# A change to a kernel

A Trainium2 kernel in raw Bass. Each change is traced through the code before it is run; then its result is given, and at the end why.

## The kernel

This version passes the check below. Parts that the changes do not touch are left out, as marked.

~~~python
from contextlib import ExitStack
import numpy as np
import concourse.bass as bass
from concourse import mybir
F32 = mybir.dt.float32
BF16 = mybir.dt.bfloat16
I32 = mybir.dt.int32
U32 = mybir.dt.uint32
ALU = mybir.AluOpType
ACT = mybir.ActivationFunctionType
AX = mybir.AxisListType
P = 128
HEADS = 16
HEAD_DIM = 16
PAIRS = HEAD_DIM // 2
# ... lines 16 to 18 left out
GROUP = 4
TERMS = [(0, 0), (0, 1), (0, 2), (1, 0), (1, 1), (2, 0)]
TROWS = len(TERMS) * HEAD_DIM
MROWS = 3
class Seq:
    def __init__(self, c, q=None):
        self.c, self.q = c, q
        self.index = c if q is None else 2 * q + c
        self.parity = c % 2
    def plus(self, n):
        return Seq(self.c + n, self.q)
class Signal:
    def __init__(self, sem, per, primed=0):
        self.sem, self.per, self.primed = sem, per, primed
    def due(self, s, n):
        return s.q is not None or s.c * self.per + n > 0
    def at(self, s, n):
        value = s.c * self.per + n + self.primed
        assert value > 0, "nothing to wait for, or prime it"
        return value if s.q is None else s.index * self.per + (n + self.primed)
def tower(nc, x, weight, w_qk, w_v, w_o, w_gate, w_exp, rope, ident, identb, mask, tables, out):
    B, S, _ = out.shape
    DEPTH, D = weight.shape
    C = D // P
    T = S // P
    E = w_gate.shape[2]
    G = HEADS // GROUP
# ... lines 46 to 49 left out
    RT = 8
# ... lines 51 to 59 left out
    N1, N2 = len(U1), len(U2)
# ... lines 61 to 65 left out
    YB = (2, 3)
    with ExitStack() as ctx:
        def sb(name, shape, dt=F32):
            return ctx.enter_context(nc.sbuf_tensor(name, shape, dt))
        def signal(name, per, primed=0):
            return Signal(ctx.enter_context(nc.semaphore(name)), per, primed)
        wqk = sb("wqk", [P, C, 4, P])
        wv = sb("wv", [P, C, D])
        wo = sb("wo", [P, C, D])
# ... lines 75 to 77 left out
        idf = sb("idf", [P, P])
# ... lines 79 to 81 left out
        before = sb("before", [P, 2, P], BF16)
# ... lines 83 to 91 left out
        xn = sb("xn", [P, T, D])
        xnT = sb("xnT", [P, C, S])
        turn = sb("turn", [P, 4, S])
        qk = sb("qk", [P, 2, 2, S])
        parts = sb("parts", [P, 3, 2, 2, S], BF16)
        qs = [sb(f"qs{p}", [TROWS + MROWS, HEADS, S], BF16) for p in range(2)]
        ks = [sb(f"ks{p}", [TROWS + MROWS, HEADS, S], BF16) for p in range(2)]
        VN = T * HEADS * 2 * HEAD_DIM
        vbuf = sb("vbuf", [P, max(2 * VN, RT * W)])
        vaug = [vbuf[:, p * VN:(p + 1) * VN].rearrange("p (i h d) -> p i h d", i=T, h=HEADS)
                for p in range(2)]
        negm = sb("negm", [P, 2, T, GROUP])
        mrest = sb("mrest", [P, 2, T, GROUP])
        mparts = sb("mparts", [P, 2, T, MROWS, GROUP], BF16)
# ... lines 106 to 115 stand in the diff
        xr = sb("xr", [P, T, W])
        xn2 = xr[:, :, 0:D]
# ... lines 118 to 123 left out
        tw = turn[0:1, :, 0:NT * E]
        tn = qk[0:1, 0, :, :].rearrange("p a s -> p (a s)")[:, 0:8 * NT].rearrange("p (a n) -> p a n", n=NT)
# ... lines 126 to 132 stand in the diff
        consts = signal("front_consts", 0)
        consts2 = signal("later_consts", 0)
# ... lines 135 to 144 left out
        xt_rdy = signal("xT_ready", C)
        qk_ps = signal("qk_in_psum", 4)
        v_ps = signal("v_in_psum", 2)
        v_rdy = signal("v_ready", 2)
        turned = signal("rope_products", 8)
        roped = signal("rope_sums", 4)
        high = signal("high_parts", 2)
        less = signal("rests", 2)
        middle = signal("middle_parts", 2)
        low = signal("low_parts", 2)
        stacked = signal("stacked", 16 * 4 * len(TERMS))
# ... lines 156 to 159 left out
        mt_ps = signal("maxT_in_psum", G)
        mt_rdy = signal("maxT_ready", G)
        m_in = [signal(f"max_rows_in{p}", 16 * G // 2) for p in range(2)]
        s2_ps = signal("scoresT_in_psum", A2)
        exped = signal("exp_done", A2)
# ... lines 165 to 174 stand in the diff
        xn2_rdy = signal("xn2_ready", T)
        x2_ps = signal("x2T_in_psum", C)
        x2_rdy = signal("x2T_ready", C)
        g_ps = signal("gates_in_psum", 1, 1)
# ... lines 179 to 181 left out
        r_step = signal("route_step", 6, 1)
# ... lines 183 to 191 left out
        y_ps = signal("y_in_psum", RT, 2)
        y_rdy = signal("y_ready", RT, 2)
        y_out = [signal(f"y{u}_scattered", 16) for u in range(RT)]
        waited = signal("waited", 0)
# ... lines 196 to 212 left out
            return probs[:, k % RING, 0:n * w].rearrange("p (h w) -> p h w", w=w)
        def value(sig, rd, n):
# ... lines 215 to 220 stand in the diff
        def tile_no(rd, u):
            return rd[0] * RT + u if rd[1] is None else rd[1] * RT + (rd[0] * RT + u)
        def later_tiles(engine, tile):
# ... lines 224 to 228 left out
        def misc(m):
            return MB + m % 2
        @block.sync
        def _(sp):
            sp.dma_start(ids_all[:, 0:B, :], x).then_inc(ids_in.sem, 16)
            for dst, src in ((idf, ident), (wqk, w_qk), (trig, rope), (wv, w_v)):
                sp.dma_start(dst[:], src).then_inc(consts.sem, 16)
            for dst, src in ((idb, identb), (causal, mask[0]), (rank, mask[1]),
                             (before, tables[0]), (cnt, tables[1]), (tok, tables[2]), (tab, tables[3]), (wg, w_gate)):
# ... lines 238 to 257 stand in the diff
                sp.wait_ge(rows_in.sem, rows_in.at(f, 16 * T))
                sp.dma_start(res[f.parity][:, :, :], emb[f.parity][:, :, :]).then_inc(res_in.sem, 16)
# ... lines 260 to 287 stand in the diff
                    sp.wait_ge(routed.sem, routed.at(b, 16 * T))
                    sp.sem_inc(xr_free.sem, 1)
            schedule(sp, start, body, lambda s: None)
            def load(rd, u):
                row = sp.value_load(tiles[0:1, 0, bass.ds(tile_no(rd, u), 1)], min_val=0, max_val=E * CAP)
                if rd != (0, None):
                    sp.wait_ge(y_out[u].sem, value(y_out[u], rd, 0))
                sp.dma_start(xin[:, u, :], routed_rows[bass.ds(row, P), :]).then_inc(tile_in[u].sem, 16)
            sp.wait_ge(ta_step.sem, N_TA)
# ... lines 297 to 302 stand in the diff
                    sp.dma_start(routed_rows[E * CAP:E * CAP + P, :], pad).then_inc(padded.sem, 16)
                if n == NA - 3:
                    sp.wait_ge(tb_step.sem, 2)
                    for e in range(E // 2):
                        pad_rows(sp, e)
                load((n // RT, None), n % RT)
            sp.wait_ge(routed.sem, B * routed.per)
            sp.wait_ge(padded.sem, 16 * (E + 1))
            sp.wait_ge(tb_step.sem, N_TB)
            later_tiles(sp, load)
            for u in range(RT):
                sp.wait_ge(y_out[u].sem, NT // RT * 16)
        @block.gpsimd
        def _(pool):
# ... lines 317 to 338 left out
            def rope_sum(f, t, eo):
                pool.wait_ge(turned.sem, turned.at(f, 4 * t + eo + 3))
                if t == 0:
                    if low.due(f, 0):
                        pool.wait_ge(low.sem, low.at(f, 0))
                nc.gpsimd.tensor_tensor(qk[:, t, eo, :], turn[:, 2 * eo, :], turn[:, 2 * eo + 1, :],
                                        ALU.add if eo else ALU.subtract).then_inc(roped.sem, 1)
# ... lines 346 to 361 left out
            def base_tile(k, i):
                pool.wait_ge(xn2_rdy.sem, xn2_rdy.at(k, i + 1))
                nc.gpsimd.tensor_tensor(xr[:, i, D:2 * D], h2[:, i, :], xn2[:, i, :],
                                        ALU.add).then_inc(base.sem, 1)
            def route(k, i):
                if i == 0:
                    pool.wait_ge(p_rdy.sem, p_rdy.at(k, 1))
                    pool.wait_ge(base.sem, base.at(k, T))
                    pool.sem_inc(waited.sem, 1)
                nc.gpsimd.indirect_dma_start(
                    out=routed_rows, in_=xr[:, i, :], in_offset=None,
                    out_offset=bass.IndirectOffsetOnAxis(ap=pos[:, 1, i:i + 1].bitcast(U32), axis=0),
                    bounds_check=E * CAP - 1, oob_is_err=False).then_inc(routed.sem, 16)
            def start(s):
                f, n = s.plus(1), s.plus(2)
                for m in (f, n):
# ... lines 378 to 386 stand in the diff
                    mask_unit(s, t // N2, t % N2)
                    if not last:
# ... lines 389 to 392 left out
                            gather(n, t - 1)
                        if t in (6, 7):
# ... lines 395 to 416 stand in the diff
                nc.gpsimd.indirect_dma_start(
                    out=out_rows, in_=y[:, u, :], in_offset=None,
                    out_offset=bass.IndirectOffsetOnAxis(ap=xin[:, u, 2 * D:2 * D + 1].bitcast(U32), axis=0),
                    bounds_check=B * S - 1, oob_is_err=False).then_inc(y_out[u].sem, 16)
# ... lines 421 to 434 left out
        def _(act):
            def copy(dst, src, done):
                nc.scalar.activation(dst, src, ACT.Copy).then_inc(done.sem, 1)
            def xT(n, c):
# ... lines 439 to 452 stand in the diff
                    act.wait_ge(stacked.sem, stacked.at(f, 0))
                copy(parts[:, 0, t, :, :], qk[:, t, :, :], high)
            def middle_part(f, t):
                act.wait_ge(less.sem, less.at(f, t + 1))
                copy(parts[:, 1, t, :, :], qk[:, t, :, :], middle)
            def max_row(s, g, bank):
                act.wait_ge(mt_ps.sem, mt_ps.at(s, g + 1))
                used = m_in[g % 2]
                if used.due(s, 16 * (g // 2)):
                    act.wait_ge(used.sem, used.at(s, 16 * (g // 2)))
                copy(mrow[:, g % 2, :], ps[0:MROWS * GROUP, bank, 0:S // 2].bitcast(BF16), mt_rdy)
            def exp_unit(s, g, k):
# ... lines 465 to 469 left out
                if pv_done.due(s, last_use):
                    act.wait_ge(pv_done.sem, pv_done.at(s, last_use))
                nc.scalar.activation(probs[:, n % RING, 0:w], ps[:, S2B + n % 2, 0:w], ACT.Exp,
# ... lines 473 to 492 stand in the diff
                xT(f, 1)
                act.wait_ge(s_init.sem, N_INIT)
                for t in range(2):
# ... lines 496 to 501 stand in the diff
                xT(n, 0)
                xT(n, 1)
            def body(s, first, last):
                f, n = s.plus(1), s.plus(2)
                for t in range(A2):
                    g, k = t // N2, t % N2
                    exp_unit(s, g, k)
                    if k == 3 and not (first and g == 0):
                        out_T(s if g else s.plus(-1), (g - 1) % G)
                    if k == 5 and g < G - 1:
                        max_row(s, g + 1, misc((2, 8, 13)[g]))
                    if not last:
                        if t == 8:
# ... lines 515 to 535 stand in the diff
                copy(xinT[:, u % 2, :, :].rearrange("p c n -> p (c n)"), ps[:, u % 2, 0:D], xi_rdy)
            def tiles_T(a, b):
                for n in range(a, b):
                    tile_T((n // RT, None), n % RT)
            def end(s):
# ... lines 541 to 551 stand in the diff
                act.wait_ge(tb_step.sem, 2)
                for x_ in range(E // 2):
                    pad_rows(act, E // 2 + x_)
                    tiles_T(13 + x_, 14 + x_)
# ... lines 556 to 559 left out
        def _(dve):
            for p in range(2):
                nc.vector.memset(vaug[p], 1.0).then_inc(s_init.sem, 1)
            for sig in (n_step[1], r_step, h2_rdy, y_rdy):
                dve.sem_inc(sig.sem, sig.primed)
# ... lines 565 to 612 left out
            def products(f, t, x_):
                dve.wait_ge(qk_ps.sem, qk_ps.at(f, 2 * t + x_ + 1))
                if roped.due(f, 2 * t):
                    dve.wait_ge(roped.sem, roped.at(f, 2 * t))
                for eo in range(2):
                    nc.vector.tensor_tensor(turn[:, 2 * eo + x_, :], ps[:, misc(4 * t + x_), :],
                                            trig[:, (eo + x_) % 2, :], ALU.mult).then_inc(turned.sem, 1)
# ... lines 620 to 627 left out
            def split_max(s, g):
                dve.wait_ge(s1_max.sem, s1_max.at(s, (g + 1) * N1))
# ... lines 630 to 634 left out
                nc.vector.tensor_tensor(r, m, q[:, :, 0, :], ALU.subtract).then_inc(m_step.sem, 1)
                dve.wait_ge(m_step.sem, m_step.at(s, 3 * g + 2))
# ... lines 637 to 657 stand in the diff
                dve.wait_ge(res_in.sem, res_in.at(k, 16))
# ... lines 659 to 665 stand in the diff
            def choose(s):
                k = s.plus(-1)
                dve.wait_ge(g_ps.sem, g_ps.at(k, 1))
                sc = ps[:, misc(18), 0:T * E].rearrange("p (i e) -> p i e", e=E)
# ... lines 670 to 683 left out
            def positions(s):
# ... lines 685 to 689 left out
                bank = misc(18)
# ... lines 691 to 697 left out
                nc.vector.tensor_tensor(slot[:, 1, :, :], slot[:, 0, :, :], onehot[:, :, :], ALU.mult)\
                    .then_inc(r_step.sem, 1)
                dve.wait_ge(r_step.sem, r_step.at(k, 5))
                nc.vector.tensor_reduce(pos[:, 0, :], slot[:, 1, :, :], AX.X, ALU.add).then_inc(r_step.sem, 1)
                dve.wait_ge(r_step.sem, r_step.at(k, 6))
# ... lines 703 to 706 left out
            def start(s):
                f, n = s.plus(1), s.plus(2)
                for piece in range(11):
                    front_norm(f, piece)
                dve.wait_ge(consts.sem, 16 * N_CONST)
# ... lines 712 to 717 stand in the diff
                                            ALU.subtract).then_inc(less.sem, 1)
                for t in range(2):
                    dve.wait_ge(middle.sem, middle.at(f, t + 1))
                    nc.vector.tensor_tensor(parts[:, 2, t, :, :], qk[:, t, :, :], parts[:, 1, t, :, :],
                                            ALU.subtract).then_inc(low.sem, 1)
                dve.wait_ge(consts2.sem, 16 * N_CONST2)
# ... lines 724 to 729 left out
            def body(s, first, last):
                f, b, n = s.plus(1), s.plus(-1), s.plus(2)
                for t in range(A1):
                    if not last or t + LEAD < A1:
                        maximum(*ahead(s, t))
                    if t % N1 == 3 and not (last and t // N1 == G - 1):
                        split_max(*ahead(s, t)[0:2])
# ... lines 737 to 761 stand in the diff
            starts = cut(0, E)
            fills = cut(E, 32)
# ... lines 764 to 835 left out
            def tile_sum(rd, u):
                dve.wait_ge(y_ps.sem, value(y_ps, rd, u + 1))
                nc.vector.tensor_tensor(y[:, u, :], ps[:, YB[u % 2], 0:D], xin[:, u, D:2 * D],
                                        ALU.add).then_inc(y_rdy.sem, 1)
            def tile_sums(a, b):
                for n in range(a, b):
                    tile_sum((n // RT, None), n % RT)
# ... lines 843 to 849 stand in the diff
                residual(e, 1)
                for piece in range(11):
                    back_norm(s, piece)
                    if piece in (1, 3, 5, 7, 8, 9):
# ... lines 854 to 862 left out
                tile_sums(14, NA)
            schedule(dve, start, body, end)
# ... lines 865 to 871 stand in the diff
                for i in range(T):
                    mm = pe.transpose(ps[:, bank, i * P:(i + 1) * P], src[:, i, c * P:(c + 1) * P], idf[:, :])
                mm.then_inc(done.sem, 1)
            def turn_xn(n, c):
                pe.wait_ge(xn_rdy.sem, xn_rdy.at(n, T))
                turn_rows(xn, misc(23 + 2 * c), c, xt_ps)
            def project_qk(f, n, c):
                mm = pe.matmul(ps[:, misc((0, 1, 4, 5)[n]), :], wqk[:, c, n, :], xnT[:, c, :],
                               start=(c == 0), stop=(c == C - 1))
                if c == C - 1:
                    mm.then_inc(qk_ps.sem, 1)
            def tokens_by(src, w, bank, tile, done):
                for c in range(C):
                    mm = pe.matmul(ps[:, bank, tile % 2 * D:(tile % 2 + 1) * D], src[:, c, tile * P:(tile + 1) * P],
                                   w[:, c, :], start=(c == 0), stop=(c == C - 1))
                if tile % 2:
                    mm.then_inc(done.sem, 1)
            def turn_max(s, g, bank):
                pe.wait_ge(m_rdy.sem, m_rdy.at(s, g + 1))
                view = ps[0:MROWS * GROUP, bank, 0:S // 2].bitcast(BF16)
                for i in range(T):
# ... lines 893 to 903 stand in the diff
                w = (i + 1) * P
                bank = S1B + at % 3
                if at == 0:
                    pe.wait_ge(stacked.sem, stacked.at(s, stacked.per))
# ... lines 908 to 911 left out
                for x_ in range(n):
# ... lines 913 to 915 left out
                    mm = pe.matmul(ps[:, bank, (x_ + 1) * w - P:(x_ + 1) * w], idb[:, :],
                                   causal[:, :], start=False, stop=True)
                mm.then_inc(s1_ps.sem, 1)
            def pass2_unit(s, g, k):
# ... lines 920 to 926 left out
                for x_ in range(n):
                    hd = g * GROUP + h0 + x_
                    mm = pe.matmul(ps[:, S2B + at % 2, x_ * w:(x_ + 1) * w],
# ... lines 930 to 932 left out
            def pv(s, g, j):
# ... lines 934 to 939 left out
                for k in units:
                    _, h0, nh = U2[k]
                    pr = p_unit(g * N2 + k, U2[k])
                    for x_ in range(nh):
                        hh = h0 + x_
                        mm = pe.matmul(ps[32 * hh:32 * hh + 32, PVB, j * P:S],
                                       vaug[s.parity][:, j, g * GROUP + hh, :], pr[:, x_, :],
                                       start=(j == 0), stop=(j == T - 1))
                    mm.then_inc(pv_done.sem, 1)
            def gates(s):
                k = s.plus(-1)
# ... lines 951 to 957 stand in the diff
                pe.wait_ge(g_step.sem, g_step.at(s.plus(-1), g_step.per))
                for i in range(T + 1):
                    for j in range(min(i + 1, T)):
                        mm = pe.matmul(ps[:, misc(18), (T + i) * E:(T + i + 1) * E],
                                       before[:, 0 if i == j else 1, :], onehot[:, j, :],
                                       start=(j == 0), stop=(j == min(i, T - 1)))
                mm.then_inc(r_ps.sem, 1)
# ... lines 965 to 967 left out
            def start(s):
# ... lines 969 to 972 left out
                pe.wait_ge(xt_rdy.sem, xt_rdy.at(f, C))
# ... lines 974 to 977 left out
                pe.wait_ge(turned.sem, turned.at(f, 2))
                for c in range(C):
                    project_qk(f, 2, c)
                pe.wait_ge(turned.sem, turned.at(f, 4))
                for c in range(C):
                    project_qk(f, 3, c)
                pe.wait_ge(turned.sem, turned.at(f, 6))
# ... lines 985 to 992 stand in the diff
                    pass1_unit(*ahead(s, t))
                    if t == A1 - 5:
                        pe.wait_ge(v_rdy.sem, v_rdy.at(f, 2))
                        turn_max(f, 0, misc(19))
                pe.wait_ge(mt_rdy.sem, mt_rdy.at(f, 1))
                turn_xn(n, 0)
                pe.wait_ge(xt_rdy.sem, xt_rdy.at(n, 1))
                turn_xn(n, 1)
            def body(s, first, last):
                f, b, n = s.plus(1), s.plus(-1), s.plus(2)
                for t in range(A2):
# ... lines 1004 to 1013 left out
                    if t == 0 and not last:
                        if first:
                            pe.wait_ge(v_rdy.sem, v_rdy.at(s, 1))
                        else:
                            pe.wait_ge(r_step.sem, r_step.at(b, 0))
                        pe.wait_ge(xt_rdy.sem, xt_rdy.at(f, 1))
                        project_qk(f, 0, 0)
                    if t == 1 and not last:
                        pe.wait_ge(xt_rdy.sem, xt_rdy.at(f, 2))
                        project_qk(f, 0, 1)
                    if t in (2, 4) and not last:
                        project_qk(f, 1, t // 4)
                    if t == 5:
                        if not last:
                            pe.wait_ge(turned.sem, turned.at(f, 2))
# ... lines 1029 to 1130 stand in the diff
                pe.wait_ge(tile_in[u].sem, value(tile_in[u], rd, 16))
                pe.wait_ge(xi_rdy.sem, value(xi_rdy, rd, u - 1))
                for c in range(C):
                    mm = pe.transpose(ps[:, u % 2, c * P:(c + 1) * P], xin[:, u, c * P:(c + 1) * P], idf[:, :])
                mm.then_inc(xi_ps.sem, 1)
            def expert_tile(rd, u):
# ... lines 1137 to 1139 left out
                for c in range(C):
                    mm = pe.matmul(ps[:, YB[u % 2], 0:D], xinT[:, u % 2, c, :],
                                   we[:, c, bass.ds(e, 1), :].rearrange("p a d -> p (a d)"),
                                   start=(c == 0), stop=(c == C - 1))
                mm.then_inc(y_ps.sem, 1)
# ... lines 1145 to 1148 left out
                    expert_tile((n // RT, None), n % RT)
            def end(s):
# ... lines 1151 to 1169 stand in the diff
                    turn_rows(xn2, misc(16 + c), c, x2_ps)
                expert_tiles(8, 9)
# ... lines 1172 to 1184 left out
def kernel(x, L0_tok_weight, L0_attn_W_qkv, L0_attn_W_o, L0_ffn_gate_w, L0_ffn_expert_w):
# ... lines 1186 to 1188 left out
    D = L0_tok_weight.shape[1]
    B, S = x.shape
    E = L0_ffn_gate_w.shape[0]
    C = D // P
# ... lines 1193 to 1207 left out
    before = np.stack([np.triu(np.ones((P, P)), 1), np.ones((P, P))], axis=1).astype(ml_dtypes.bfloat16)
# ... lines 1209 to 1230 left out
~~~

## The check

Each version is built for the chip and then run in the instruction-level simulator with its race detector on. The run must end, and the outputs must be finite and agree with the reference within bounds. A version can fail by a data race, a semaphore race, a deadlock, NaN or inf, wrong values, a read of memory that it has not written, or a refusal by the build. The simulator fills memory that was never written with NaN and refuses most reads of bytes that still belong to an earlier tile.

## Change 1, to the kernel above

~~~diff
--- before.py
+++ after.py
@@ -106,10 +106,9 @@
         mrow = sb("mrow", [MROWS * GROUP, 2, S], BF16)
         probs = sb("probs", [P, RING, 512])
         oT = sb("oT", [P, 2, S])
-        rden = sb("rden", [P, 2, T * GROUP])
-        attn = sb("attn", [P, T, D])
+        araw = sb("araw", [P, 2, S])
         res = [sb(f"res{p}", [P, T, D]) for p in range(2)]
-        bT = sb("bT", [P, C, S])
+        aT = sb("aT", [P, C, S])
         h2 = sb("h2", [P, T, D])
         gate = sb("gate", [P, 2, T, E])
         gmax = sb("gmax", [P, 2, T])
@@ -126,7 +125,7 @@
         pad = probs[:, 0:2, :].rearrange("p a s -> p (a s)")[:, 0:W]
         y = probs[:, 4:8, :].rearrange("p a (b d) -> p (a b) d", d=D)
         xin = vbuf[:, 0:RT * W].rearrange("p (u w) -> p u w", w=W)
-        xinT = xnT.rearrange("p c s -> p (c s)")[:, 0:2 * D].rearrange("p (u c n) -> p u c n", u=2, c=C)
+        xinT = xn.rearrange("p i d -> p (i d)")[:, 0:2 * D].rearrange("p (u c n) -> p u c n", u=2, c=C)
         ps = ctx.enter_context(nc.psum_tensor("ps", [P, 8, 512], F32))
         NORM_STEPS = 2 * T + 2 + 3 * 3
         ids_in = signal("ids_in", 0)
@@ -165,10 +164,8 @@
         masked = signal("probs_masked", A2)
         pv_done = signal("pv_done", A2)
         ot_rdy = signal("oT_ready", G)
-        o_ps = signal("o_in_psum", G)
-        rd_rdy = signal("denominators", G)
-        at_rdy = signal("attn_ready", G)
-        aT_ps = signal("attnT_in_psum", C, 1)
+        o_in = signal("outputs_moved", 16 * 2 * G)
+        rd_rdy = signal("denominators_inverted", C)
         aT_rdy = signal("attnT_ready", C)
         wo_ps = signal("proj_in_psum", 2)
         h2_rdy = signal("h2_ready", 2, 1)
@@ -215,6 +212,16 @@
             c, r = rd
             base_value = c * sig.per + n + sig.primed
             return base_value if r is None else r * sig.per + base_value
+        def stack(engine, f, part, t):
+            part_rdy = (high, middle, low)[part]
+            engine.wait_ge(part_rdy.sem, part_rdy.at(f, t + 1))
+            dst = (qs, ks)[t][f.parity]
+            for n, term in enumerate(TERMS):
+                if term[t] == part:
+                    for eo in range(2):
+                        r = n * HEAD_DIM + eo * PAIRS
+                        engine.dma_start(dst[r:r + PAIRS, :, :], parts[:, part, t, eo, :])\
+                            .then_inc(stacked.sem, 16)
         def pad_rows(engine, e):
             row = engine.value_load(cnt_i[0:1, e:e + 1], min_val=e * CAP, max_val=(e + 1) * CAP - P)
             engine.dma_start(routed_rows[bass.ds(row, P), :], pad).then_inc(padded.sem, 16)
@@ -238,20 +245,19 @@
                 sp.dma_start(dst[:], src).then_inc(consts2.sem, 16)
             for p in range(2):
                 sp.dma_start(ks[p][TROWS:TROWS + MROWS, :, :], tables[4]).then_inc(consts2.sem, 16)
-            def stack(f, part, t):
-                part_rdy = (high, middle, low)[part]
-                sp.wait_ge(part_rdy.sem, part_rdy.at(f, t + 1))
-                dst = (qs, ks)[t][f.parity]
-                for n, term in enumerate(TERMS):
-                    if term[t] == part:
-                        for eo in range(2):
-                            r = n * HEAD_DIM + eo * PAIRS
-                            sp.dma_start(dst[r:r + PAIRS, :, :], parts[:, part, t, eo, :])\
-                                .then_inc(stacked.sem, 16)
             def max_rows(s, g):
                 sp.wait_ge(mt_rdy.sem, mt_rdy.at(s, g + 1))
                 sp.dma_start(qs[s.parity][TROWS:TROWS + MROWS, g * GROUP:(g + 1) * GROUP, :],
                              mrow[:, g % 2, :]).then_inc(m_in[g % 2].sem, 16)
+            def move_out(s, g):
+                sp.wait_ge(ot_rdy.sem, ot_rdy.at(s, g + 1))
+                used = g // 2
+                if aT_rdy.due(s, used):
+                    sp.sem_inc(waited.sem, 1)
+                    sp.wait_ge(aT_rdy.sem, aT_rdy.at(s, used))
+                half = slice(g % 2 * (P // 2), (g % 2 + 1) * (P // 2))
+                for x_ in range(2):
+                    sp.dma_start(araw[half, x_, :], oT[x_:P:2, g % 2, :]).then_inc(o_in.sem, 16)
             def keep_residual(f, s):
                 if h2_rdy.due(s, 0):
                     sp.wait_ge(h2_rdy.sem, h2_rdy.at(s, 0))
@@ -260,28 +266,32 @@
             def start(s):
                 f = s.plus(1)
                 keep_residual(f, s)
+                sp.dma_start(wo[:], w_o).then_inc(consts2.sem, 16)
                 for part in range(3):
-                    stack(f, part, 0)
-                    stack(f, part, 1)
-                sp.dma_start(wo[:], w_o).then_inc(consts2.sem, 16)
+                    stack(sp, f, part, 0)
                 max_rows(f, 0)
                 sp.dma_start(we[:], w_exp).then_inc(experts_in.sem, 16)
             def body(s, first, last):
                 f, b = s.plus(1), s.plus(-1)
+                if not first:
+                    move_out(b, G - 1)
                 max_rows(s, 1)
                 if not last:
                     if s2_ps.due(s, 0):
                         sp.wait_ge(s2_ps.sem, s2_ps.at(s, 0))
-                    stack(f, 0, 0)
-                    stack(f, 1, 0)
+                    stack(sp, f, 0, 0)
+                    stack(sp, f, 1, 0)
+                move_out(s, 0)
                 max_rows(s, 2)
                 if not last:
-                    stack(f, 0, 1)
-                    stack(f, 2, 0)
-                    stack(f, 1, 1)
-                    stack(f, 2, 1)
+                    stack(sp, f, 0, 1)
+                    stack(sp, f, 2, 0)
+                    stack(sp, f, 1, 1)
+                    stack(sp, f, 2, 1)
                     keep_residual(f, s)
+                move_out(s, 1)
                 max_rows(s, 3)
+                move_out(s, 2)
                 if not last:
                     max_rows(f, 0)
                 if not first:
@@ -297,6 +307,7 @@
             sp.wait_ge(pv_done.sem, (B - 1) * pv_done.per)
             for n in range(NA):
                 if n == VN // W:
+                    move_out(Seq(B - 1), G - 1)
                     sp.wait_ge(pv_done.sem, B * pv_done.per)
                 if n == RT:
                     sp.wait_ge(tb_step.sem, 1)
@@ -378,9 +389,6 @@
                     gather_start(m)
                     for i in range(T):
                         gather(m, i)
-                for t in range(2):
-                    for eo in range(2):
-                        rope_sum(f, t, eo)
             def body(s, first, last):
                 f, b, n = s.plus(1), s.plus(-1), s.plus(2)
                 for t in range(A2):
@@ -395,22 +403,19 @@
                             rope_sum(f, 0, t - 6)
                         if t == 9:
                             rest(f, 0)
-                        if t in (13, 14):
-                            rope_sum(f, 1, t - 13)
-                        if t == 15:
+                        if t in (12, 13):
+                            rope_sum(f, 1, t - 12)
+                        if t == 14:
                             low_part(f, 0)
-                        if t == 17:
+                        if t == 16:
                             rest(f, 1)
-                        if t == 20:
+                        if t == 19:
                             low_part(f, 1)
                     if not first:
-                        if 33 <= t < 33 + T:
-                            base_tile(b, t - 33)
-                        if t in (41, 42):
-                            route(b, t - 41)
-                        if t == 43:
-                            route(b, 2)
-                            route(b, 3)
+                        if 30 <= t < 30 + T:
+                            base_tile(b, t - 30)
+                        if 37 <= t < 37 + T:
+                            route(b, t - 37)
             def scatter(rd, u):
                 pool.wait_ge(y_rdy.sem, value(y_rdy, rd, u + 1))
                 pool.sem_inc(waited.sem, 1)
@@ -439,14 +444,16 @@
                 act.wait_ge(xt_ps.sem, xt_ps.at(n, c + 1))
                 if v_ps.due(n, 0):
                     act.wait_ge(v_ps.sem, v_ps.at(n, 0))
+                if n.c > 1 and g_ps.due(n.plus(-3), 1):
+                    act.wait_ge(g_ps.sem, g_ps.at(n.plus(-3), 1))
                 copy(xnT[:, c, :], ps[:, misc(23 + 2 * c), :], xt_rdy)
             def v_half(s, k):
                 f = s.plus(1)
                 act.wait_ge(v_ps.sem, v_ps.at(f, k + 1))
                 if pv_done.due(s, 0):
                     act.wait_ge(pv_done.sem, pv_done.at(s, 0))
-                copy(vaug[f.parity][:, 2 * k:2 * k + 2, :, 0:HEAD_DIM],
-                     ps[:, misc(12 + 3 * k), :].rearrange("p (i h d) -> p i h d", i=2, d=HEAD_DIM), v_rdy)
+                copy(vaug[f.parity][:, 2 * k:2 * k + 2, :, :].rearrange("p i h (d a) -> p i h d a", a=2)[:, :, :, :, 0],
+                     ps[:, misc(12 - k), :].rearrange("p (i h d) -> p i h d", i=2, d=HEAD_DIM), v_rdy)
             def high_part(f, t):
                 act.wait_ge(roped.sem, roped.at(f, 2 * t + 2))
                 if stacked.due(f, 0):
@@ -473,20 +480,15 @@
                                      scale=HEAD_DIM ** -0.5).then_inc(exped.sem, 1)
             def out_T(s, g):
                 act.wait_ge(pv_done.sem, pv_done.at(s, (g + 1) * N2))
-                if o_ps.due(s, g - 1):
-                    act.wait_ge(o_ps.sem, o_ps.at(s, g - 1))
+                if o_in.due(s, 32 * (g - 1)):
+                    act.wait_ge(o_in.sem, o_in.at(s, 32 * (g - 1)))
                 copy(oT[:, g % 2, :], ps[:, PVB, :], ot_rdy)
-            def attn_T(s, c):
-                k = s.plus(-1)
-                act.wait_ge(aT_ps.sem, aT_ps.at(k, c + 1))
-                if g_ps.due(k, 0):
-                    act.wait_ge(g_ps.sem, g_ps.at(k, 0))
-                copy(bT[:, c, :], ps[:, misc(6 + c), :], aT_rdy)
             def x2_T(s, c):
                 k = s.plus(-1)
                 act.wait_ge(x2_ps.sem, x2_ps.at(k, c + 1))
-                act.wait_ge(wo_ps.sem, wo_ps.at(k, 2))
-                copy(bT[:, c, :], ps[:, misc(16 + c), :], x2_rdy)
+                if s.c < B - 1:
+                    act.wait_ge(v_ps.sem, v_ps.at(s.plus(1), 2))
+                copy(xnT[:, c, :], ps[:, misc(16 + c), :], x2_rdy)
             def start(s):
                 f, n = s.plus(1), s.plus(2)
                 xT(f, 0)
@@ -496,6 +498,8 @@
                     high_part(f, t)
                 for t in range(2):
                     middle_part(f, t)
+                for part in range(3):
+                    stack(act, f, part, 1)
                 v_half(s, 0)
                 v_half(s, 1)
                 max_row(f, 0, misc(19))
@@ -515,21 +519,19 @@
                             high_part(f, 0)
                         if t == 11:
                             middle_part(f, 0)
-                        if t == 16:
+                        if t == 14:
                             high_part(f, 1)
-                        if t == 19:
+                        if t == 18:
                             middle_part(f, 1)
-                        if t in (26, 31):
-                            v_half(s, t // 31)
+                        if t in (23, 25):
+                            v_half(s, t // 25)
                         if t == 38:
                             max_row(f, 0, misc(19))
-                        if t in (42, 43):
-                            xT(n, t - 42)
+                        if t in (41, 42):
+                            xT(n, t - 41)
                     if not first:
-                        if t in (13, 15):
-                            attn_T(s, t // 15)
-                        if t in (34, 35):
-                            x2_T(s, t - 34)
+                        if t in (29, 31):
+                            x2_T(s, t // 31)
             def tile_T(rd, u):
                 act.wait_ge(xi_ps.sem, value(xi_ps, rd, u + 1))
                 act.wait_ge(y_ps.sem, value(y_ps, rd, u - 1))
@@ -541,11 +543,7 @@
                 e = s.plus(1)
                 act.sem_inc(xi_rdy.sem, xi_rdy.primed)
                 out_T(s, G - 1)
-                tiles_T(0, 1)
-                attn_T(e, 0)
-                attn_T(e, 1)
-                tiles_T(1, 3)
-                tiles_T(3, 9)
+                tiles_T(0, 9)
                 x2_T(e, 0)
                 x2_T(e, 1)
                 tiles_T(9, 13)
@@ -637,21 +635,14 @@
                 nc.vector.tensor_copy(q[:, :, 1, :], r).then_inc(m_step.sem, 1)
                 dve.wait_ge(m_step.sem, m_step.at(s, 3 * g + 3))
                 nc.vector.tensor_tensor(q[:, :, 2, :], r, q[:, :, 1, :], ALU.subtract).then_inc(m_rdy.sem, 1)
-            def divide(s, g, bank):
-                dve.wait_ge(o_ps.sem, o_ps.at(s, g + 1))
-                o = ps[:, bank, :].rearrange("p (n d) -> p n d", d=2 * HEAD_DIM)
-                r = rden[:, g % 2, :]
-                nc.vector.reciprocal(r, o[:, :, HEAD_DIM]).then_inc(rd_rdy.sem, 1)
-                dve.wait_ge(rd_rdy.sem, rd_rdy.at(s, g + 1))
-                if g == 0:
-                    if aT_ps.due(s, 0):
-                        dve.wait_ge(aT_ps.sem, aT_ps.at(s, 0))
-                w = GROUP * HEAD_DIM
-                nc.vector.tensor_tensor(
-                    attn[:, :, g * w:(g + 1) * w].rearrange("p i (h d) -> p i h d", d=HEAD_DIM),
-                    ps[:, bank, :].rearrange("p (i h d) -> p i h d", i=T, d=2 * HEAD_DIM)[:, :, :, 0:HEAD_DIM],
-                    r.rearrange("p (i h a) -> p i h a", i=T, a=1).to_broadcast([P, T, GROUP, HEAD_DIM]),
-                    ALU.mult).then_inc(at_rdy.sem, 1)
+            def divide(s, c):
+                dve.wait_ge(o_in.sem, o_in.at(s, 64 * (c + 1)))
+                if c == 0 and wo_ps.due(s, 0):
+                    dve.wait_ge(wo_ps.sem, wo_ps.at(s, 0))
+                nc.vector.reciprocal(araw[:, 1, :], araw[:, 1, :]).then_inc(rd_rdy.sem, 1)
+                dve.wait_ge(rd_rdy.sem, rd_rdy.at(s, c + 1))
+                nc.vector.tensor_tensor(aT[:, c, :], araw[:, 0, :], araw[:, 1, :], ALU.mult)\
+                    .then_inc(aT_rdy.sem, 1)
             def residual(s, half):
                 k = s.plus(-1)
                 dve.wait_ge(wo_ps.sem, wo_ps.at(k, half + 1))
@@ -659,7 +650,7 @@
                 if base.due(k, 0):
                     dve.wait_ge(base.sem, base.at(k, 0))
                 nc.vector.tensor_tensor(h2[:, 2 * half:2 * half + 2, :], res[k.parity][:, 2 * half:2 * half + 2, :],
-                                        ps[:, misc(10 + half), :].rearrange("p (i d) -> p i d", i=2),
+                                        ps[:, misc(6 + half), :].rearrange("p (i d) -> p i d", i=2),
                                         ALU.add).then_inc(h2_rdy.sem, 1)
             def over(v):
                 return v.unsqueeze(2).to_broadcast([P, T, E])
@@ -712,6 +703,10 @@
                 for t in range(2):
                     products(f, t, 0)
                     products(f, t, 1)
+                    for eo in range(2):
+                        dve.wait_ge(turned.sem, turned.at(f, 4 * t + eo + 3))
+                        nc.vector.tensor_tensor(qk[:, t, eo, :], turn[:, 2 * eo, :], turn[:, 2 * eo + 1, :],
+                                                ALU.add if eo else ALU.subtract).then_inc(roped.sem, 1)
                 for t in range(2):
                     dve.wait_ge(high.sem, high.at(f, t + 1))
                     nc.vector.tensor_tensor(qk[:, t, :, :], qk[:, t, :, :], parts[:, 0, t, :, :],
@@ -737,25 +732,25 @@
                     if not last:
                         if t in (1, 4):
                             products(f, 0, t // 4)
-                        if t in (9, 12):
-                            products(f, 1, t // 12)
-                        for piece in {16: (0,), 17: (1,), 18: (2, 3), 20: (4, 5), 22: (6, 7), 23: (8,),
-                                      33: (9,), 34: (10,)}.get(t, ()):
+                        if t in (8, 11):
+                            products(f, 1, t // 11)
+                        for piece in {10: (0,), 12: (1,), 13: (2, 3), 17: (4, 5), 18: (6, 7), 32: (8,), 33: (9,),
+                                      35: (10,)}.get(t, ()):
                             front_norm(n, piece)
                     if not first:
                         if t == 7:
-                            divide(b, G - 1, misc(3))
-                        if t in (20, 23):
-                            residual(s, t // 23)
-                        for piece in {21: (0,), 22: (1,), 24: (2, 3), 26: (4, 5), 27: (6, 7), 28: (8,), 30: (9,),
-                                      31: (10,)}.get(t, ()):
+                            divide(b, 1)
+                        if t in (14, 19):
+                            residual(s, t // 19)
+                        for piece in {15: (0,), 16: (1,), 20: (2,), 21: (3,), 22: (4, 5), 23: (6, 7), 24: (8,),
+                                      26: (9,), 27: (10,)}.get(t, ()):
                             back_norm(b, piece)
-                        if t == 37:
+                        if t == 34:
                             choose(s)
-                        if t == 39:
+                        if t == 36:
                             positions(s)
-                    if t in (18, 29, 40):
-                        divide(s, t // N1 - 1, misc((9, 14, 21)[t // N1 - 1]))
+                    if t == 29:
+                        divide(s, 0)
             k = [0]
             def cut(at, n):
                 return tab[:, at:at + n]
@@ -843,7 +838,7 @@
             def end(s):
                 e = s.plus(1)
                 first_tiles()
-                divide(s, G - 1, misc(3))
+                divide(s, 1)
                 make_pad()
                 tile_sums(0, 2)
                 residual(e, 0)
@@ -865,7 +860,7 @@
             later_tiles(dve, tile_sum)
         @block.tensor
         def _(pe):
-            for sig in (aT_ps, g_ps, y_ps):
+            for sig in (g_ps, y_ps):
                 pe.sem_inc(sig.sem, sig.primed)
             pe.wait_ge(consts.sem, 16 * N_CONST)
             def turn_rows(src, bank, c, done):
@@ -893,11 +888,6 @@
                     mm = pe.transpose(view[:, i * P:(i + 1) * P],
                                       mparts[:, g % 2, i, :, :].rearrange("p a h -> p (a h)"), idb[:, :])
                 mm.then_inc(mt_ps.sem, 1)
-            def turn_out(s, g, bank):
-                pe.wait_ge(ot_rdy.sem, ot_rdy.at(s, g + 1))
-                for i in range(T):
-                    mm = pe.transpose(ps[:, bank, i * P:(i + 1) * P], oT[:, g % 2, i * P:(i + 1) * P], idf[:, :])
-                mm.then_inc(o_ps.sem, 1)
             def pass1_unit(s, g, k):
                 i, h0, n = U1[k]
                 at = g * N1 + k
@@ -951,7 +941,7 @@
                 pe.wait_ge(x2_rdy.sem, x2_rdy.at(k, C))
                 for i in range(T):
                     for c in range(C):
-                        mm = pe.matmul(ps[:, misc(18), i * E:(i + 1) * E], bT[:, c, i * P:(i + 1) * P],
+                        mm = pe.matmul(ps[:, misc(18), i * E:(i + 1) * E], xnT[:, c, i * P:(i + 1) * P],
                                        wg[:, c, :], start=(c == 0), stop=(c == C - 1))
                 mm.then_inc(g_ps.sem, 1)
             def ranks(s):
@@ -985,8 +975,8 @@
                 tokens_by(xnT, wv, misc(12), 0, v_ps)
                 tokens_by(xnT, wv, misc(12), 1, v_ps)
                 pe.wait_ge(turned.sem, turned.at(f, 8))
-                tokens_by(xnT, wv, misc(15), 2, v_ps)
-                tokens_by(xnT, wv, misc(15), 3, v_ps)
+                tokens_by(xnT, wv, misc(11), 2, v_ps)
+                tokens_by(xnT, wv, misc(11), 3, v_ps)
                 pe.wait_ge(s_init.sem, N_INIT)
                 pe.wait_ge(consts2.sem, 16 * N_CONST2)
                 for t in range(A1 - LEAD, A1):
@@ -1029,102 +1019,70 @@
                         else:
                             pe.wait_ge(r_step.sem, r_step.at(b, 0))
                         turn_max(s, 1, misc(2))
-                    if t == 7 and not first:
-                        if not last:
-                            pe.wait_ge(turned.sem, turned.at(f, 4))
+                    if t in (7, 8) and not last:
+                        pe.wait_ge(mt_rdy.sem, mt_rdy.at(s, 2))
+                        project_qk(f, 2, t - 7)
+                    if t in (9, 11) and not last:
+                        pe.wait_ge(turned.sem, turned.at(f, 4))
+                        project_qk(f, 3, t // 11)
+                    if t in (13, 14) and not first:
+                        pe.wait_ge(aT_rdy.sem, aT_rdy.at(b, C))
+                        if last:
+                            pe.wait_ge(mt_rdy.sem, mt_rdy.at(s, 2))
                         else:
-                            pe.wait_ge(xt_rdy.sem, xt_rdy.at(f, 2))
-                        turn_out(b, G - 1, misc(3))
-                    if t in (8, 9) and not last:
-                        pe.wait_ge(mt_rdy.sem, mt_rdy.at(s, 2))
-                        project_qk(f, 2, t - 8)
-                    if t in (11, 12) and not last:
-                        if first:
-                            pe.wait_ge(turned.sem, turned.at(f, 4))
-                        else:
-                            pe.wait_ge(at_rdy.sem, at_rdy.at(b, G))
-                        project_qk(f, 3, t - 11)
-                    if t == 13 and not first:
-                        pe.wait_ge(at_rdy.sem, at_rdy.at(b, G))
-                        if not last:
                             pe.wait_ge(turned.sem, turned.at(f, 6))
-                        else:
-                            pe.wait_ge(mt_rdy.sem, mt_rdy.at(s, 2))
-                        turn_rows(attn, misc(6), 0, aT_ps)
-                    if t == 15 and not first:
-                        if not last:
-                            pe.wait_ge(turned.sem, turned.at(f, 8))
-                        turn_rows(attn, misc(7), 1, aT_ps)
+                        tokens_by(aT, wo, misc(6), t - 13, wo_ps)
                     if t == 16:
                         if first:
                             pe.wait_ge(turned.sem, turned.at(f, 6))
                         else:
-                            pe.wait_ge(aT_rdy.sem, aT_rdy.at(b, 1))
+                            pe.wait_ge(h2_rdy.sem, h2_rdy.at(b, 1))
                         turn_max(s, 2, misc(8))
-                    if t == 18:
+                    if t in (18, 19) and not first:
+                        if last:
+                            pe.wait_ge(xt_rdy.sem, xt_rdy.at(f, 2))
+                        else:
+                            pe.wait_ge(turned.sem, turned.at(f, 8))
+                        tokens_by(aT, wo, misc(7), t - 16, wo_ps)
+                    if t in (22, 23) and not last:
+                        pe.wait_ge(mt_rdy.sem, mt_rdy.at(s, 3))
+                        tokens_by(xnT, wv, misc(12), t - 22, v_ps)
+                    if t in (24, 25) and not last:
                         if first:
                             pe.wait_ge(turned.sem, turned.at(f, 8))
                         else:
-                            pe.wait_ge(aT_rdy.sem, aT_rdy.at(b, 2))
-                        turn_out(s, 0, misc(9))
-                    if t in (19, 20) and not first:
-                        pe.wait_ge(aT_rdy.sem, aT_rdy.at(b, C))
-                        pe.wait_ge(mt_rdy.sem, mt_rdy.at(s, 3))
-                        tokens_by(bT, wo, misc(10), t - 19, wo_ps)
-                    if t in (22, 23) and not first:
-                        pe.wait_ge(at_rdy.sem, at_rdy.at(s, 1))
-                        tokens_by(bT, wo, misc(11), t - 20, wo_ps)
-                    if t in (25, 26) and not last:
-                        if first:
+                            pe.wait_ge(h2_rdy.sem, h2_rdy.at(b, 2))
+                        tokens_by(xnT, wv, misc(11), t - 22, v_ps)
+                    if t == 27:
+                        if last:
+                            pe.wait_ge(h2_rdy.sem, h2_rdy.at(b, 2))
+                        else:
+                            pe.wait_ge(v_rdy.sem, v_rdy.at(f, 2))
+                        turn_max(s, 3, misc(13))
+                    if t == 29 and not first:
+                        pe.wait_ge(xn2_rdy.sem, xn2_rdy.at(b, T))
+                        if last:
                             pe.wait_ge(mt_rdy.sem, mt_rdy.at(s, 3))
                         else:
-                            pe.wait_ge(h2_rdy.sem, h2_rdy.at(b, 1))
-                        tokens_by(xnT, wv, misc(12), t - 25, v_ps)
-                    if t == 27:
-                        if first:
-                            pe.wait_ge(at_rdy.sem, at_rdy.at(s, 1))
-                        else:
-                            pe.wait_ge(h2_rdy.sem, h2_rdy.at(b, 2))
-                        turn_max(s, 3, misc(13))
-                    if t == 29:
-                        if last:
-                            pe.wait_ge(h2_rdy.sem, h2_rdy.at(b, 1))
-                        else:
                             pe.wait_ge(v_rdy.sem, v_rdy.at(f, 1))
-                        turn_out(s, 1, misc(14))
-                    if t in (30, 31) and not last:
+                        turn_rows(xn2, misc(16), 0, x2_ps)
+                    if t == 31 and not first:
                         pe.wait_ge(mt_rdy.sem, mt_rdy.at(s, 4))
-                        tokens_by(xnT, wv, misc(15), t - 28, v_ps)
-                    if t == 34 and not first:
-                        pe.wait_ge(xn2_rdy.sem, xn2_rdy.at(b, T))
-                        pe.wait_ge(at_rdy.sem, at_rdy.at(s, 2))
-                        turn_rows(xn2, misc(16), 0, x2_ps)
-                    if t == 35 and not first:
-                        if last:
-                            pe.wait_ge(mt_rdy.sem, mt_rdy.at(s, 4))
-                        else:
-                            pe.wait_ge(v_rdy.sem, v_rdy.at(f, 2))
                         turn_rows(xn2, misc(17), 1, x2_ps)
-                    if t == 37 and not first:
+                    if t == 33 and not first:
                         gates(s)
+                    if t == 36 and not first:
+                        ranks(s)
                     if t == 38 and not last:
                         if first:
-                            pe.wait_ge(v_rdy.sem, v_rdy.at(f, 2))
+                            pe.wait_ge(mt_rdy.sem, mt_rdy.at(s, 4))
                         else:
                             pe.wait_ge(x2_rdy.sem, x2_rdy.at(b, 2))
                         turn_max(f, 0, misc(19))
-                    if t == 39 and not first:
-                        ranks(s)
-                    if t == 40:
-                        if not last:
-                            pe.wait_ge(mt_rdy.sem, mt_rdy.at(f, 1))
-                        else:
-                            pe.wait_ge(x2_rdy.sem, x2_rdy.at(b, 2))
-                        turn_out(s, 2, misc(21))
+                    if t == 41 and not last:
+                        pe.wait_ge(mt_rdy.sem, mt_rdy.at(f, 1))
+                        turn_xn(n, 0)
                     if t == 42 and not last:
-                        pe.wait_ge(at_rdy.sem, at_rdy.at(s, 3))
-                        turn_xn(n, 0)
-                    if t == 43 and not last:
                         pe.wait_ge(xt_rdy.sem, xt_rdy.at(n, 1))
                         turn_xn(n, 1)
             def turn_tile(rd, u):
@@ -1151,19 +1109,14 @@
                 e = s.plus(1)
                 pv(s, G - 1, 2)
                 pv(s, G - 1, 3)
-                pe.wait_ge(at_rdy.sem, at_rdy.at(s, 3))
-                turn_out(s, G - 1, misc(3))
                 pe.wait_ge(ta_step.sem, N_TA)
                 pe.wait_ge(experts_in.sem, 16)
                 turn_tile((0, None), 0)
-                pe.wait_ge(at_rdy.sem, at_rdy.at(s, G))
-                pe.wait_ge(r_step.sem, r_step.at(s, 0))
-                turn_rows(attn, misc(6), 0, aT_ps)
-                turn_rows(attn, misc(7), 1, aT_ps)
                 expert_tiles(0, 2)
                 pe.wait_ge(aT_rdy.sem, aT_rdy.at(s, C))
+                pe.wait_ge(r_step.sem, r_step.at(s, 0))
                 for tile in range(T):
-                    tokens_by(bT, wo, misc(10 + tile // 2), tile, wo_ps)
+                    tokens_by(aT, wo, misc(6 + tile // 2), tile, wo_ps)
                 expert_tiles(2, 8)
                 pe.wait_ge(xn2_rdy.sem, xn2_rdy.at(s, T))
                 for c in range(C):
~~~

### Trace

1. The hunks in order.
- Buffers: `rden`, `attn` and `bT` go. `araw` [P,2,S] and `aT` [P,C,S] come. `xinT` moves from `xnT` to `xn`.
- Signals: `o_ps`, `at_rdy` and `aT_ps` go. `o_in` comes, per = 16*2*G = 128, and `rd_rdy` gets per C.
- `stack` takes an engine. SP gains `move_out`, which copies `oT` to `araw`.
- Pool: `rope_sum` leaves `start`, and body slots move.
- ScalarE: `xT` gains a `g_ps` wait, `v_half` writes interleaved columns and reads `misc(12 - k)`, `out_T` waits on `o_in`, `attn_T` goes, `x2_T` writes `xnT`, and slots move.
- VectorE: `divide(s, c)` works on `araw`, `residual` reads `misc(6 + half)`, the start rope sums arrive, and slots move.
- TensorE: `turn_out` goes, the projections read `aT`, and the bank schedule is rewritten, `end` included.

2. Layout. Is the new output order right? `vaug` is memset to 1.0 and `v_half` fills column 2d, so column 2d+1 stays one. PSUM row 32*hh+2d holds the output and row 32*hh+2d+1 the denominator. `oT[x_:P:2, g % 2, :]` takes 64 rows into `araw[half, x_, :]`, 4 heads of 16 dims. With c = g//2 this gives head*16+d inside the chunk, the row order `wo` needs. The partition step is in dim 0. Shapes agree.

3. PSUM parity banks, body t=0..42. Does each bank's next writer wait for its last reader?
- Even: misc(4) at t=7 waits `mt_rdy` 2 (reader of misc(2)). misc(6) at 13 waits `turned` 6. misc(8) at 16 waits `h2_rdy` 1. misc(12) at 22 waits `mt_rdy` 3. misc(16) at 29 waits `v_rdy` 1. misc(18) waits `x2_rdy`.
- Odd: misc(5) at 9 waits `turned` 4. misc(7) at 18 waits `turned` 8. misc(11) at 24 waits `h2_rdy` 2. misc(13) at 27 waits `v_rdy` 2. misc(17) at 31 waits `mt_rdy` 4. misc(19) at 38 waits `x2_rdy` 2. misc(23) at 41 waits `mt_rdy(f,1)`, and misc(25) waits `xt_rdy(n,1)`.
- On the last body, misc(6) waits `mt_rdy` 2, misc(7) waits `xt_rdy(f,2)`, misc(13) waits `h2_rdy` 2 and misc(16) waits `mt_rdy` 3. Every bank has its wait.

4. `xnT` now serves two uses. `x2_T` waits `v_ps(f,2)` before overwriting, after all q, k and v projections of f. `xT(n, c)` waits `g_ps.at(n.plus(-3), 1)`, the gates of b, their last reader. For the first body, n-3 = -1 and due gives 0, so it is skipped. In the tail, `xinT` lives in `xn`, whose last transposes are behind TensorE's `xt_rdy(f, 2)` wait in the last body. Closed.

5. Start rope sums. `products(f,1,0)` waits `roped` 2, which VectorE itself produced for t=0. Each sum waits `turned` at 4t+eo+3, so both of its products have completed. ScalarE stacks after its own high and middle parts. VectorE's low parts need only `middle`. No cycle.

6. SP order. `move_out(s,0)` needs ScalarE's out_T at t=14, and the following `max_rows(s,2)` feeds group 2 at t=22. `move_out(s,1)` needs t=25, before group 3 at t=33. `move_out(s,2)` needs out_T at t=36 and `aT_rdy` 1 from VectorE t=29. In the tail, `move_out(Seq(B-1), G-1)` needs `out_T(s, G-1)`, the first copy in ScalarE's `end`. No deadlock shows.

7. `araw` and `aT` reuse. For g=0,1, `move_out` waits `aT_rdy.at(s,0)`. For g=2,3 it waits `aT_rdy.at(s,1)`. The first `divide` waits `wo_ps.at(s,0)`. These lines protect both buffers.

8. `o_in` as a count. Each `move_out` adds 32 through two DMAs. `out_T(s,g)` waits 128s+32(g-1), to show that group g-2 has left slot g%2. Can that value arrive from other DMAs? SP never waits on `o_in`. Besides `ot_rdy`, the only gates in `move_out` are `aT_rdy` ones, so groups 0 and 1 may be in flight together, and so may 2 and 3.
- g=1 waits 128s. Group 0 of s is issued only after all divides of s-1. Sound.
- g=3 waits 128s+64. Group 2 is issued after divide 0, which waited 64. Sound.
- g=0 waits 128s-32, with groups 2 and 3 of s-1 possibly both in flight.
- g=2 waits 128s+32, with groups 0 and 1 possibly both in flight.
The Trainium skill's DMA page says that two in-flight DMAs sharing one semaphore can fill an intermediate count before the first has landed. Issue order on SP gives no completion order.

9. Does another chain order those two waits? The unit shapes (128 to 512 columns a head) give N1 = N2 = 11 and A1 = A2 = 44. `split_max` at t%11==3 and TensorE's `A1 - 5` slot fit LEAD = 18. With three S1 banks, TensorE's pass 1 at t would need VectorE's maximum of t-3. The reuse wait itself is in omitted lines.
- g=0, ScalarE t=14: pass 1 near t=11 follows VectorE's t=8, after `divide(b,1)` at t=7, which waited for the full 128s. Also TensorE at t=13 waits `aT_rdy.at(b, C)`. Ordered.
- g=2, ScalarE t=36, not last: pass 1 at t=33 follows VectorE's t=30, after `divide(s,0)` at t=29, which waited 64. Ordered.

10. g=2 in the last body. There `if not last or t + LEAD < A1` ends the maxima at t=25, so the pass 1 chain ends before t=29. What else might carry VectorE's t=29 wait to ScalarE's t=36?
- TensorE t=27 needs `h2_rdy` (VectorE t=19) and `m_rdy` (t=25).
- t=29 needs `xn2_rdy`, last back_norm piece at t=27.
- t=33 `gates` needs `x2_rdy`, from ScalarE.
- t=36 `ranks` needs `g_step`, from `choose` at t=34, but nothing printed makes unit 36's scores or group 2's pv wait for it.
- Pool's base tiles need only `xn2_rdy`.
No printed line closes it. SP issues `move_out(s,1)` before `max_rows(s,3)`, which group 3 needs, so group 1's DMAs are already issued when `out_T(s,2)` waits for 128s+32. Increments of groups 0 and 1 can both make up that count, while group 0's read of `oT` slot 0 may be unfinished. `m_in`, used for the same two-slot pattern, has one semaphore per parity; `o_in` has one in all.

11. Weighing. Layout, banks, aliases and SP order hold. The one open place is the shared `o_in` count at `out_T(s,2)` in the last body. It is an intermediate DMA count with a later pair unordered against the wait. A race on `oT` bytes would be its consequence, so the semaphore fault should come first. The omitted TensorE lines leave some chance that another wait covers it.

Verdict before the run: it fails with a semaphore race (chance of passing: 36 in 100).

### Result

The version failed with a semaphore race.

~~~text
SemaphoreRace: Activation (I-3259) waits for semaphore $138 outputs_moved >= 928, which can be met by SP (I-360) (incremented it to 912), SP (I-361) (incremented it to 928) and also by SP (I-367) (incremented it to 944), SP (I-368) (incremented it to 960): on hardware the wait may pass after either.
~~~

## Trying a fix

Step 10 found it: the message's 928 is 128*7+32, `out_T(s, 2)` of the last body. I-360 and I-361 are group 0's copies, I-367 and I-368 group 1's, all on one `o_in`. One semaphore per `oT` slot, as `m_in` has, makes the count exact.

~~~diff
--- before.py
+++ after.py
@@ -165,5 +165,5 @@
         pv_done = signal("pv_done", A2)
         ot_rdy = signal("oT_ready", G)
-        o_in = signal("outputs_moved", 16 * 2 * G)
+        o_in = [signal(f"outputs_moved{p}", 16 * G) for p in range(2)]
         rd_rdy = signal("denominators_inverted", C)
         aT_rdy = signal("attnT_ready", C)
@@ -258,5 +258,5 @@
                 half = slice(g % 2 * (P // 2), (g % 2 + 1) * (P // 2))
                 for x_ in range(2):
-                    sp.dma_start(araw[half, x_, :], oT[x_:P:2, g % 2, :]).then_inc(o_in.sem, 16)
+                    sp.dma_start(araw[half, x_, :], oT[x_:P:2, g % 2, :]).then_inc(o_in[g % 2].sem, 16)
             def keep_residual(f, s):
                 if h2_rdy.due(s, 0):
@@ -481,6 +481,7 @@
             def out_T(s, g):
                 act.wait_ge(pv_done.sem, pv_done.at(s, (g + 1) * N2))
-                if o_in.due(s, 32 * (g - 1)):
-                    act.wait_ge(o_in.sem, o_in.at(s, 32 * (g - 1)))
+                used = o_in[g % 2]
+                if used.due(s, 32 * (g // 2)):
+                    act.wait_ge(used.sem, used.at(s, 32 * (g // 2)))
                 copy(oT[:, g % 2, :], ps[:, PVB, :], ot_rdy)
             def x2_T(s, c):
@@ -637,5 +638,6 @@
                 nc.vector.tensor_tensor(q[:, :, 2, :], r, q[:, :, 1, :], ALU.subtract).then_inc(m_rdy.sem, 1)
             def divide(s, c):
-                dve.wait_ge(o_in.sem, o_in.at(s, 64 * (c + 1)))
+                for moved in o_in:
+                    dve.wait_ge(moved.sem, moved.at(s, 32 * (c + 1)))
                 if c == 0 and wo_ps.due(s, 0):
                     dve.wait_ge(wo_ps.sem, wo_ps.at(s, 0))
~~~

Each semaphore now gains 64 per sequence, 32 per group. The next group of a slot cannot be issued before `ot_rdy` from an `out_T` that waited for the slot's earlier copies, so every awaited count has one source. `divide` waits for both slots and still sees groups 2c and 2c+1. SP's order is unchanged, so no cycle is added. One more semaphore is small beside those removed. The main risk is a second fault in the last body or the tail. Chance of passing: 83 in 100.

The patched version passed the check.

The run confirms that one semaphore per `oT` slot passes the check; the patched version was not run on a chip. The patch cures the fault: each awaited count on `o_in[g % 2]` can be met only by that slot's own copies. SP still issues groups 0 and 1 with no completion wait between them, so no overlap is given up. The `out_T` and `divide` hunks were not tested apart. No other place to mend shows.

## Why change 1 failed

The Trainium skill's DMA page gives the rule: two DMAs in flight on one semaphore can make up a count before the earlier has landed. A chip would be exposed too: slot 0 could be overwritten while group 0 is still being read. How likely that timing is was not run. Before the change `out_T` waited on `o_ps`, incremented by TensorE transposes that complete in order.

The trace in hindsight. Steps 8 and 10 decided it and hold: step 8 set out the shared count and step 10 picked g=2 of the last body. That s=7 is the last sequence is likely, since B is not printed. Steps 9 and 10 rested on left-out lines: N1 = N2 = 11, LEAD = 18, and the reuse wait of the three S1 banks. The result settles the doubt of step 11, whether an omitted TensorE wait covers the pair: none does. Consistent with step 9, the report names no earlier sequence. A race on `oT` bytes was not reported, and the patched version passed with no second fault behind the first.

To carry over. When compute-produced handoffs become DMAs over a two-slot buffer, check each wait for an intermediate count on a shared semaphore, the last iteration included: unless another chain already orders the waiter behind the completion increments that the wait counts, or the next slot's DMA is ordered after the wait or after those increments, its increments can meet it.
